# A change to a kernel

A Trainium2 kernel in raw Bass. Each change is traced through the code before it is run; then its result is given, and at the end why.

## The inputs

From the reference program:

~~~python
kernel_name = 'mk_cond_resid_d2_seqx_r2_552d44'
~~~

The reference program's inputs, by name, type and shape:

~~~text
x: float32 [4, 1024, 512]
itok_B_0_15: int32 [4]
itok_B_0_2: int32 [4]
L0_cond_fc1_w: float32 [2048, 512]
L0_cond_fc1_b: float32 [2048]
L0_cond_fc2_w: float32 [384, 2048]
L0_cond_fc2_b: float32 [384]
L0_cond_experts_w: float32 [16, 128, 2048]
L0_cond_experts_b: float32 [16, 128]
L1_cond_W1: float32 [512, 128]
L1_cond_b1: float32 [128]
L1_cond_v: float32 [128]
~~~

## The kernel

This version passes the check below. Parts that the changes do not touch are left out, as marked.

~~~python
import concourse.bass as bass
from concourse import mybir
from contextlib import ExitStack
NB, SEQ, D = 4, 1024, 512
HID, SHARED, PART = 2048, 384, 128
A = 128
P = 128
TT = 512
HC, DC, OC = HID // P, D // P, D // P
CH = SEQ // P
# ... lines 11 to 54 stand in the diff
        rows.append(x1_tasks(s))
    if t == 0 and kind == "loop":
        rows.append(pool_tasks(s))
# ... lines 58 to 98 stand in the diff
    with ctx:
        def sb(name, shape, dt=f32):
            return ctx.enter_context(nc.sbuf_tensor(name, shape, dt))
        def pb(name):
            return ctx.enter_context(nc.psum_tensor(name, [P, 512], f32))
        def sem(name):
            return ctx.enter_context(nc.semaphore(name))
        w1T = sb("w1T", [P, HC, D])
        w2T = sb("w2T", [P, HC, D])
        w1h, w1l = sb("w1h", [P, 2, D], f32r), sb("w1l", [P, 2, D], f32r)
        w2h, w2l = sb("w2h", [P, 2, D], f32r), sb("w2l", [P, 2, D], f32r)
# ... lines 110 to 116 stand in the diff
        W1h, W1l = sb("W1h", [P, DC, A], f32r), sb("W1l", [P, DC, A], f32r)
        Ph, Pl = sb("Ph", [P, CH, P], f32r), sb("Pl", [P, CH, P], f32r)
        Ws = sb("Ws", [P, CH, P], f32r)
        E4 = sb("E4", [P, CH, P], f32r)
# ... lines 121 to 123 left out
        ident = sb("ident", [P, P])
        ones2 = sb("ones2", [P, 2], f32r)
        ones8 = sb("ones8", [CH, P])
        rep = sb("rep", [CH, GROUPS, 32])
        K0, KS, KP, KC = (sb(n, [P, MW]) for n in ("K0", "KS", "KP", "KC"))
        kt = sb("kt", [P, MW])
        TM = sb("TM", [P, MW])
# ... lines 131 to 137 stand in the diff
        F8, G8 = sb("F8", [CH, P + 1]), sb("G8", [CH, P + 1])
        DG = sb("DG", [CH, CH])
        st = sb("st", [P, 2 * CH + 1])
        t88, m0 = sb("t88", [CH, CH]), sb("m0", [CH, P])
# ... lines 142 to 167 stand in the diff
        passed = sem("passed")
# ... lines 169 to 175 stand in the diff
                eng.wait_ge(s, value)
        def wait_used(eng, kind, b, pos):
            eng.wait_ge(bank_read[bank_of(kind, pos)], bank_turn(kind, b, pos) + 1)
        def gate(eng, s, value):
            wait(eng, s, value)
            eng.sem_inc(passed, 1)
# ... lines 182 to 186 left out
        def slot_no(b, t, s):
            return b * 2 * HC + (t * HC + s)
        def tile_before(b, t):
            return b * 2 + (t - 1)
        def batch_of(ap, b):
            return ap[bass.ds(b, 1)]
# ... lines 193 to 248 stand in the diff
            def link(ins):
                steps[0] += 1
                ins.then_inc(gstep, 1)
                pool.wait_ge(gstep, steps[0])
# ... lines 253 to 255 left out
                    out=ap, in_=ap, compare_op=ALU.not_equal if equal else ALU.is_ge, fill=fill,
                    base=k * base, pattern=[[k * coef, count]], channel_multiplier=k * cm)
# ... lines 258 to 272 stand in the diff
                link(nc.gpsimd.memset(tile[:, :], 0.0))
            link(nc.gpsimd.memset(KC[:, :], 0.0))
            for gr in range(GROUPS):
# ... lines 276 to 279 left out
            for gr in range(GROUPS):
                rows = slice(32 * gr, 32 * gr + 32)
# ... lines 282 to 298 left out
            def part(kind, b):
# ... lines 300 to 313 left out
                then(nc.gpsimd.tensor_scalar(kt[:, :], KS[:, :], tyf[:, 2:3], None, ALU.mult))
                then(nc.gpsimd.tensor_scalar(TM[:, :], KP[:, :], tyf[:, 1:2], None, ALU.mult))
                then(nc.gpsimd.tensor_tensor(TM[:, :], TM[:, :], kt[:, :], ALU.add))
# ... lines 317 to 324 stand in the diff
                            nc.gpsimd.tensor_tensor(oo[:, c % OUTS, :], oo[:, c % OUTS, :], xnl[:, c, :].bitcast(f32),
                                                    ALU.add).then_inc(row_sum, 1)
            run(pool, part)
        @block.tensor
        def _(pe):
            def three(ps, ah, al, bh, bl, first, last):
                nc.tensor.matmul(ps, ah, bh, start=first, stop=False)
                nc.tensor.matmul(ps, ah, bl, start=False, stop=False)
# ... lines 333 to 345 stand in the diff
                last.then_inc(fc1_done, 1)
            def fc2(b, t, s):
                ring, S = s % 2, slot_no(b, t, s)
                pe.wait_ge(w2lo, S + 1)
                pe.wait_ge(hlo, S + 1)
                for oc in range(OC):
                    if s == 0:
                        wait(pe, ysum, tile_before(b, t) * OC + (oc + 1))
# ... lines 354 to 371 stand in the diff
                        last = nc.tensor.transpose(bank[:, i * P:(i + 1) * P], x1T[:, i, c * P:(c + 1) * P], ident[:, :])
                elif task[0] == "attn":
                    if kind == "first":
                        pe.wait_ge(W1lo, 1)
                    for dc in range(DC):
                        pe.wait_ge(x1lo, T1 * OC + (dc + 1))
                        last = three(bank[:, :], W1h[:, dc, :], W1l[:, dc, :], xh[1 - t][:, dc, :], xl[1 - t][:, dc, :],
                                     dc == 0, dc == DC - 1)
                elif task[0] == "score":
                    wait_used(pe, kind, b, at(kind, t, ("attn",)))
                    if kind == "first":
                        pe.wait_ge(vz_done, 1)
                    for i in range(CT):
                        last = nc.tensor.matmul(bank[0:CH, 0:P], vz[:, (1 - t) * CT + i, :], th[:, i * P:(i + 1) * P],
                                                start=(i == 0), stop=(i == CT - 1))
                elif task[0] == "stats":
# ... lines 388 to 390 left out
                    last = nc.tensor.matmul(bank[:, 2 * CH:2 * CH + 1], rep[:, :, :].rearrange("c g k -> c (g k)"),
                                            F8[:, P:P + 1], start=True, stop=True)
                elif task[0] == "bc":
                    pe.wait_ge(chain, b * NCHAIN)
                    for i in range(CT):
                        c = task[1] * CT + i
                        last = nc.tensor.matmul(bank[:, i * P:(i + 1) * P], ident[0:CH, c:c + 1].to_broadcast([CH, P]),
                                                m8[:, :], start=True, stop=True)
                elif task[0] == "sums":
                    pe.wait_ge(Elo, b)
                    wait_used(pe, kind, b, at(kind, t, ("xn", CT - 1)))
                    for c in range(CH):
# ... lines 403 to 415 stand in the diff
                        last = nc.tensor.matmul(two, Ws[:, c, :], B1s[:, :], start=False, stop=True)
                elif task[0] == "pool":
                    c = task[1]
                    three(bank[:, :], Ph[:, c, :], Pl[:, c, :], xnh[:, c, :], xnl[:, c, :], True, False)
                    last = nc.tensor.matmul(bank[:, :], Ws[:, c, :], Bs[:, :], start=False, stop=True)
                last.then_inc(job_done, 1)
            def part(kind, b):
# ... lines 423 to 444 stand in the diff
            def hi(out_, in_):
# ... lines 446 to 471 stand in the diff
                    hi(xh[1 - t][:, oc, :], x1T[:, oc, :]).then_inc(x1hi, 1)
                elif task[0] == "xn":
                    if task[1] == 0 and t == 1 and kind == "loop":
                        wait_used(act, kind, b, at(kind, 0, ("pool", CH - 1)))
                    hi(xnh[:, (1 - t) * CT + task[1], :], bank[:, :]).then_inc(xnhi, 1)
                elif task[0] == "attn":
                    nc.scalar.activation(th[:, :], bank[:, :], ACT.Tanh, bias=bcol[:, R_B1:R_B1 + 1]
                                         ).then_inc(bank_read[bank_of(kind, pos)], 1)
                elif task[0] == "expE":
# ... lines 481 to 492 stand in the diff
                    hi(B1s[:, :], bank[:, 0:2]).then_inc(sumhi, 1)
            def part(kind, b):
                for t, s, early, late in BODIES[kind]:
                    if kind != "tail":
                        S, ring = slot_no(b, t, s), s % 2
                        split_w1(kind, b, t, s)
# ... lines 499 to 522 stand in the diff
            def lo(out_, in_, hi_):
                return nc.vector.tensor_tensor(out_, in_, hi_.bitcast(f32), ALU.subtract)
            def task_part(kind, b, t, task, pos):
# ... lines 526 to 551 stand in the diff
                elif task[0] == "x1":
                    oc = task[1]
                    dve.wait_ge(ysum, T1 * OC + (oc + 1))
                    nc.vector.tensor_tensor(x1T[:, oc, :], x1T[:, oc, :], xl[1 - t][:, oc, :].bitcast(f32),
                                            ALU.add).then_inc(x1_done, 1)
                elif task[0] == "x1lo":
                    oc = task[1]
                    dve.wait_ge(x1hi, T1 * OC + (oc + 1))
                    lo(xl[1 - t][:, oc, :], x1T[:, oc, :], xh[1 - t][:, oc, :]).then_inc(x1lo, 1)
                elif task[0] == "xn":
                    c = (1 - t) * CT + task[1]
                    dve.wait_ge(xnhi, T1 * CT + (task[1] + 1))
                    if task[1] == 0 and t == 1 and kind == "loop":
                        dve.wait_ge(row_sum, b * CH)
# ... lines 566 to 573 left out
                elif task[0] == "stats":
                    nc.vector.tensor_copy(st[:, :], bank[:, 0:2 * CH + 1]).then_inc(used, 1)
# ... lines 576 to 578 left out
                elif task[0] == "bc":
# ... lines 580 to 583 left out
                    half = slice(task[1] * TT, (task[1] + 1) * TT)
                    cross = TM[:, P + task[1] * CT:P + (task[1] + 1) * CT]
                    nc.vector.scalar_tensor_tensor(
                        Wf[:, half].rearrange("p (c n) -> p c n", c=CT), bank[:, :].rearrange("p (c n) -> p c n", c=CT),
                        st[:, 2 * CH:2 * CH + 1], cross.unsqueeze(2).to_broadcast([P, CT, P]), ALU.add, ALU.add
# ... lines 589 to 608 stand in the diff
                elif task[0] == "sums1":
# ... lines 610 to 625 stand in the diff
                ins.then_inc(chain, 1)
                dve.wait_ge(chain, b * NCHAIN + (number - NCHAIN))
            def maxima(b):
# ... lines 629 to 631 left out
                nc.vector.tensor_scalar(DG[:, :], ident[0:CH, 0:CH], F8[:, P:P + 1], None, ALU.mult).then_inc(chain, 1)
            def row_maxima(b):
                nc.vector.tensor_tensor(Ef[:, :], st[:, 0:CH], st[:, CH:2 * CH], ALU.subtract).then_inc(chain, 1)
# ... lines 635 to 637 left out
                link(nc.vector.scalar_tensor_tensor(m0[:, :], G8[:, 1:P + 1], TM[0:CH, NP_:NP_ + 1], m0[:, :],
                                                    ALU.add, ALU.max), b, 8)
                link(nc.vector.scalar_tensor_tensor(m0[:, :], F8[:, 0:P], TM[0:CH, NS:NS + 1], m0[:, :],
                                                    ALU.add, ALU.max), b, 9)
# ... lines 642 to 650 stand in the diff
                        nc.vector.tensor_copy(diagonal[:, ::CH + 1], bcol[:, R_V:R_V + 1].to_broadcast([P, CH])
                                              ).then_inc(vz_done, 1)
                    if kind != "tail":
                        S, ring = slot_no(b, t, s), s % 2
                        nxt = (s + 1) % HC
                        dve.wait_ge(w1hi, S + 2)
# ... lines 657 to 689 stand in the diff
    build(nc, *args)
    r = run_bass_kernel_spmd(nc, [arrays], core_ids=[0])
    return r.results[0]["out_x"]
~~~

## The check

Each version is built for the chip and then run in the instruction-level simulator with its race detector on. The run must end, and the outputs must be finite and agree with the reference within bounds. A version can fail by a data race, a semaphore race, a deadlock, NaN or inf, wrong values, a read of memory that it has not written, or a refusal by the build. The simulator fills memory that was never written with NaN and refuses most reads of bytes that still belong to an earlier tile.

## Change 1, to the kernel above

~~~diff
--- before.py
+++ after.py
@@ -11,44 +11,30 @@
 CT = TT // P
 NEG = -1.0e30
 GROUPS = 4
-RAW = 4
 OUTS = 4
+BC = CH // 2
 TRI = slice(0, P)
 CROSS = slice(P, P + CH)
 SEEN = slice(P + CH, P + 2 * CH)
 CNT = slice(P + 2 * CH, P + 3 * CH)
 NS, NP_, NC = P + 3 * CH, P + 3 * CH + 1, P + 3 * CH + 2
 MW = P + 3 * CH + 4
-R_FC1, R_FC2, R_EXP, R_B1, R_V = 0, HC, HC + SHARED // P, HC + SHARED // P + NB, HC + SHARED // P + NB + 1
-NBR = R_V + 1
-BANK = {"x", "w1", "w2", "xn", "attn", "score", "stats", "bc", "sums", "sums1", "den", "pool"}
-LOADED = {"x", "w1", "w2"}
-PROLOGUE = [("x", 0, 0, 0), ("x", 0, 0, 1), ("w1", 0), ("x", 0, 0, 2), ("x", 0, 0, 3), ("w1", 1)]
+R_FC1, R_FC2, R_B1, R_V, R_EXP = 0, HC, HC + SHARED // P, HC + SHARED // P + 1, HC + SHARED // P + 2
+NFIX, NBR = R_EXP, R_EXP + NB
+W1_LOADS = [(0, 1), (1, 2), (2, 4), (4, 8), (8, 12), (12, 16)]
+BANK = {"xn", "attn", "score", "stats", "bc", "sums", "sums1", "den", "pool"}
 def each(kind):
     return [(kind, oc) for oc in range(OC)]
 def x1_tasks(s):
     return {0: ([], each("ysum")), 1: ([], each("x1")), 2: (each("x1lo"), [("xn", 0)]), 3: ([("xn", 1)], [("attn",)]),
             4: ([("xn", 2)], [("xn", 3)]), 5: ([("score",)], [])}.get(s, ([], []))
 def pool_tasks(s):
-    return {6: ([("stats",)], []), 8: ([("bc", 0)], [("bc", 1)]), 9: ([], [("expE",), ("expPW",)]),
-            10: ([("sums",)], [("sums1",)]), 11: ([("den",)], []), 12: ([("pool", 0)], [("pool", 1)]),
-            13: ([("pool", 2)], [("pool", 3)]), 14: ([("pool", 4)], [("pool", 5)]),
+    return {6: ([("stats",)], []), 8: ([("bc", 0)], [("bc", 1)]), 9: ([], [("expE",), ("expPW", 0)]),
+            10: ([("sums",), ("expPW", 1)], [("sums1",)]), 11: ([("den", 0, CH)], []),
+            12: ([("pool", 0)], [("pool", 1)]), 13: ([("pool", 2)], [("pool", 3)]), 14: ([("pool", 4)], [("pool", 5)]),
             15: ([("pool", 6)], [("pool", 7)])}.get(s, ([], []))
 def load_tasks(kind, t, s):
-    x_ = lambda c: ("x", t, 1 - t, c)
-    if kind == "first" and t == 0:
-        w1 = [("w1", s + 2)] if s + 2 < HC else []
-        w2 = {0: [(0, 0), (1, 0), (2, 0), (3, 0)], 3: [(2, 1), (3, 1)]}.get(
-            s, [((s - 1) % 4, 1)] if s < 3 else [(s % 4, s // 4 + 1)] if s < 12 else [])
-        w2 = [("w2", ob, q, 0) for ob, q in w2]
-        late = {12: [x_(0)], 13: [x_(1)], 14: [x_(2)], 15: [x_(3)]}.get(s, [])
-        return w1 + w2[:len(w2) // 2], w2[len(w2) // 2:] + late
-    if t == 0:
-        ex = lambda q: ("w2", OC - 1, q, 0)
-        return {2: ([ex(1)], []), 5: ([], [x_(0)]), 6: ([], [x_(1)]), 7: ([ex(2)], [x_(2)]), 9: ([x_(3)], []),
-                11: ([], [ex(3)])}.get(s, ([], []))
-    return {5: ([], [x_(0)]), 6: ([x_(1)], []), 8: ([x_(2)], []), 10: ([x_(3)], []),
-            12: ([("w2", OC - 1, 0, 1)], [])}.get(s, ([], []))
+    return {5: ([], [("x", 0)]), 6: ([], [("x", 1)]), 7: ([("x", 2)], [("x", 3)])}.get(s, ([], []))
 def slot_tasks(kind, t, s):
     rows = [load_tasks(kind, t, s)]
     if t == 1 or kind == "loop":
@@ -58,41 +44,37 @@
     return sum((r[0] for r in rows), []), sum((r[1] for r in rows), [])
 TAIL_ORDER = [("ysum", 0), ("ysum", 1), ("x1", 0), ("ysum", 2), ("x1", 1), ("x1lo", 0), ("ysum", 3), ("x1", 2),
               ("x1lo", 1), ("x1", 3), ("x1lo", 2), ("x1lo", 3), ("attn",), ("xn", 0), ("score",), ("xn", 1), ("stats",),
-              ("expE",), ("xn", 2), ("xn", 3), ("sums",), ("sums1",), ("bc", 0), ("bc", 1), ("expPW",), ("den",)] + \
-             [("pool", c) for c in range(CH)]
+              ("expE",), ("xn", 2), ("xn", 3), ("bc", 0), ("bc", 1), ("sums",), ("sums1",), ("expPW", 0), ("expPW", 1),
+              ("den", 0, BC)] + [("pool", c) for c in range(BC)] + [("den", BC, CH)] + [("pool", c) for c in range(BC, CH)]
 def body(kind):
-    job = load = len(PROLOGUE) if kind == "first" else 0
+    job = 0
     out = []
     for t, s in [(0, 0)] if kind == "tail" else [(t, s) for t in range(2) for s in range(HC)]:
         rows = []
         for part in ([], TAIL_ORDER) if kind == "tail" else slot_tasks(kind, t, s):
             rows.append([])
             for task in part:
-                rows[-1].append((task, job, load))
+                rows[-1].append((task, job))
                 job += task[0] in BANK
-                load += task[0] in LOADED
         out.append((t, s, *rows))
-    return out, job, load
-FIRST, J0, L0 = body("first")
-LOOP, J, L = body("loop")
-TAIL, _, _ = body("tail")
-assert J % 2 == 0 and L % RAW == 0
+    return out, job
+FIRST, J0 = body("first")
+LOOP, J = body("loop")
+TAIL, _ = body("tail")
 BODIES = {"first": FIRST, "loop": LOOP, "tail": TAIL}
+JB, JB_TAIL = 2, 4
+assert J % JB == 0 and (J0 + (NB - 1) * J) % JB == 0
 def job_of(kind, b, pos):
     return pos if kind == "first" else b * J + (J0 - J + pos)
 def bank_of(kind, pos):
-    return pos % 2 if kind == "first" else (J0 + pos) % 2
+    return pos % JB_TAIL if kind == "tail" else (pos if kind == "first" else J0 + pos) % JB
 def bank_turn(kind, b, pos):
-    return pos // 2 if kind == "first" else b * (J // 2) + ((J0 + pos) // 2 - J // 2)
+    if kind == "tail":
+        return pos // JB_TAIL + ((J0 + (NB - 1) * J) // JB if pos % JB_TAIL < JB else 0)
+    return pos // JB if kind == "first" else b * (J // JB) + ((J0 + pos) // JB - J // JB)
 def at(kind, t, task):
-    return next(pos for tt, _, early, late in BODIES[kind] for k, pos, _ in early + late if tt == t and k == task)
-def at_before(t, task):
-    return at("loop", t, task) - J
-def raw_of(kind, pos):
-    return pos % RAW if kind == "first" else (L0 + pos) % RAW
-def raw_turn(kind, b, pos):
-    return pos // RAW if kind == "first" else b * (L // RAW) + ((L0 + pos) // RAW - L // RAW)
-def build(nc, x, tok_e, tok_t, fc1_w, fc1_b, fc2_w, fc2_b, exp_w, exp_b, W1, b1, v, out):
+    return next(pos for tt, _, early, late in BODIES[kind] for k, pos in early + late if tt == t and k == task)
+def build(nc, x, tok_e, tok_t, fc1_w, fc2_w, exp_w, exp_b, W1, biases, out):
     f32, f32r, i32 = mybir.dt.float32, mybir.dt.float32r, mybir.dt.int32
     ALU, ACT, AX = mybir.AluOpType, mybir.ActivationFunctionType, mybir.AxisListType
     ctx = ExitStack()
@@ -110,7 +92,7 @@
         xh = [sb(f"xh{i}", [P, DC, TT], f32r) for i in range(2)]
         xl = [sb(f"xl{i}", [P, DC, TT], f32r) for i in range(2)]
         x1T = sb("x1T", [P, OC, TT])
-        raw = sb("raw", [P, RAW, 512])
+        raw = sb("raw", [P, DC, TT])
         g = sb("g", [P, 2, TT])
         hh, hl = sb("hh", [P, 2, TT], f32r), sb("hl", [P, 2, TT], f32r)
         xnh, xnl = sb("xnh", [P, CH, D], f32r), sb("xnl", [P, CH, D], f32r)
@@ -131,7 +113,6 @@
         ty = sb("ty", [P, 1], i32)
         tyf = sb("tyf", [P, 4])
         cnti = sb("cnti", [P, 2 * CH], i32)
-        brow = sb("brow", [NBR, P])
         bcol = sb("bcol", [P, NBR])
         vz = sb("vz", [P, CH, CH])
         s8a, s8 = sb("s8a", [CH, P]), sb("s8", [CH, P])
@@ -142,26 +123,30 @@
         mc = sb("mc", [CH, 1])
         m8 = sb("m8", [CH, P])
         Ef = sb("Ef", [P, CH])
+        E1 = sb("E1", [P, GROUPS, 32], f32r)
         rd = sb("rd", [P, CH])
         Pf = x1T[:, 0:2, :].rearrange("p a n -> p (a n)")
         oo = x1T
+        xfull, last_rows = w1T[:, 0:CH, :], w1T[:, CH:2 * CH, :]
         Wf = x1T[:, 2:4, :].rearrange("p a n -> p (a n)")
         yb = [pb(f"y{i}") for i in range(OC)]
         hb = [pb(f"h{i}") for i in range(2)]
-        jb = [pb(f"j{i}") for i in range(2)]
-        raw_in = [sem(f"raw_in{i}") for i in range(RAW)]
+        jb = [pb(f"j{i}") for i in range(JB)] + hb
+        raw_in = [sem(f"raw_in{i}") for i in range(DC)]
+        w1_in = [sem(f"w1_in{i}") for i in range(len(W1_LOADS))]
+        w2_in, exp_in = [sem(f"w2_in{q}") for q in range(4)], [sem(f"exp_in{q}") for q in range(4)]
         bias_in, W1_in, type_in = sem("bias_in"), sem("W1_in"), sem("type_in")
         out_put = [sem(f"out_put{i}") for i in range(OUTS)]
         const_done, mask_done = sem("const_done"), sem("mask_done")
         gstep = sem("gstep")
-        bias_turned, bcol_done, vz_done = sem("bias_turned"), sem("bcol_done"), sem("vz_done")
+        vz_done = sem("vz_done")
         job_done = sem("job_done")
-        bank_read = [sem(f"bank_read{i}") for i in range(2)]
+        bank_read = [sem(f"bank_read{i}") for i in range(JB_TAIL)]
         fc1_done, fc2_done = sem("fc1_done"), sem("fc2_done")
         w1hi, w1lo, w2hi, w2lo = sem("w1hi"), sem("w1lo"), sem("w2hi"), sem("w2lo")
         W1hi, W1lo = sem("W1hi"), sem("W1lo")
         gelu_done, hhi, hlo = sem("gelu_done"), sem("hhi"), sem("hlo")
-        xhi, xnhi = sem("xhi"), sem("xnhi")
+        xhi, xlo, xnhi = sem("xhi"), sem("xlo"), sem("xnhi")
         ysum, x1_done, x1hi, x1lo = sem("ysum"), sem("x1_done"), sem("x1hi"), sem("x1lo")
         chain = sem("chain")
         exp_done = sem("exp_done")
@@ -169,7 +154,7 @@
         Ehi, Elo = sem("Ehi"), sem("Elo")
         PWhi, Plo, Wlo = sem("PWhi"), sem("Plo"), sem("Wlo")
         sumhi = sem("sumhi")
-        rd_done, row_sum = sem("rd_done"), sem("row_sum")
+        rd_done, row_sum, xfull_done = sem("rd_done"), sem("row_sum"), sem("xfull_done")
         NCHAIN, DIAG = 10, 3
         def wait(eng, s, value):
             if not (isinstance(value, int) and value <= 0):
@@ -193,56 +178,70 @@
         block = ctx.enter_context(nc.Block())
         @block.sync
         def _(sp):
-            order = {k: [r[0] for _, _, early, late in BODIES[k] for r in early + late if r[0][0] in LOADED] for k in ("first", "loop")}
-            order["first"] = PROLOGUE + order["first"]
-            def source(task, b):
-                if task[0] == "x":
-                    _, ahead, t, c = task
-                    rows = batch_of(x, (b + ahead) % NB)
-                    return rows[:, t * TT + c * P:t * TT + (c + 1) * P, :].rearrange("o p n -> (o p) n")
-                if task[0] == "w1":
-                    return fc1_w[task[1] * P:(task[1] + 1) * P, :]
-                _, ob, q, ahead = task
-                if ob < OC - 1:
-                    return fc2_w[ob * P:(ob + 1) * P, q * 512:(q + 1) * 512]
-                e = sp.value_load(batch_of(tok_e, (b + ahead) % NB).rearrange("(o n) -> o n", o=1),
-                                  min_val=0, max_val=exp_w.shape[0] - 1)
-                return batch_of(exp_w, e)[:, :, q * 512:(q + 1) * 512].rearrange("o p n -> (o p) n")
-            def load(kind, b, n):
-                slot = raw_of(kind, n)
-                sp.dma_start(raw[:, slot, :], source(order[kind][n], b)).then_inc(raw_in[slot], 16)
-            def follow(kind, b, pos, n):
-                gate(sp, job_done, job_of(kind, b, pos) + 1)
-                if n + RAW < len(order[kind]):
-                    load(kind, b, n + RAW)
-                else:
-                    load("loop", b + 1, n + RAW - len(order[kind]))
+            def load_x(kind, b, t, dc):
+                rows = batch_of(x, (b + t) % NB)
+                gate(sp, xlo, (b * 2 + t) * DC + (dc + 1))
+                sp.dma_start(raw[:, dc, :], rows[:, dc * P:(dc + 1) * P, (1 - t) * TT:(2 - t) * TT].rearrange("o p n -> (o p) n")
+                             ).then_inc(raw_in[dc], 16)
+            def load_expert(e, q):
+                sp.dma_start(w2T[:, 4 * q:4 * q + 4, SHARED:OC * P],
+                             batch_of(exp_w, e)[:, :, 4 * q:4 * q + 4, :].rearrange("o p c n -> (o p) c n")
+                             ).then_inc(exp_in[q], 16)
+            def expert_of(b):
+                return sp.value_load(batch_of(tok_e, b).rearrange("(o n) -> o n", o=1), min_val=0, max_val=exp_w.shape[0] - 1)
             def part(kind, b):
                 if kind != "first":
                     gate(sp, mask_done, b - 1)
                     sp.dma_start(ty[:, :], batch_of(tok_t, b - 1).rearrange("(o n) -> o n", o=1).to_broadcast([P, 1])
                                  ).then_inc(type_in, 16)
                 for t, s, early, late in BODIES[kind]:
-                    for task, pos, n in early + late:
-                        if task[0] in LOADED:
-                            follow(kind, b, pos, n)
+                    if s == 0 and kind != "tail":
+                        for dc in range(DC):
+                            load_x(kind, b, t, dc)
+                    for task, pos in early + late:
                         if task[0] == "pool":
                             c = task[1]
-                            gate(sp, row_sum, b * CH + (c + 1 - CH))
-                            sp.dma_start(batch_of(out, b - 1)[:, c * P:(c + 1) * P, :].rearrange("o p n -> (o p) n"),
-                                         oo[:, c % OUTS, :]).then_inc(out_put[c % OUTS], 16)
-            for n in range(RAW):
-                load("first", 0, n)
-            for n in range(len(PROLOGUE)):
-                follow("first", 0, n, n)
-                if n == 1:
-                    sp.dma_start(x1T[:, 0, :].rearrange("p (c a) -> p c a", c=DC),
-                                 W1.rearrange("(c p) a -> p c a", p=P)).then_inc(W1_in, 16)
+                            rows = last_rows[:, c, :] if kind == "tail" else oo[:, c % OUTS, :]
+                            if kind == "tail":
+                                sp.wait_ge(bank_read[bank_of(kind, pos)], bank_turn(kind, b, pos) + 1)
+                            else:
+                                gate(sp, row_sum, b * CH + (c + 1 - CH))
+                            sp.dma_start(batch_of(out, b - 1)[:, c * P:(c + 1) * P, :].rearrange("o p n -> (o p) n"), rows
+                                         ).then_inc(out_put[c % OUTS], 16)
+                    if t == 1 and s == 0:
+                        e = expert_of((b + 1) % NB)
+                    if t == 1 and s % 4 == 3:
+                        gate(sp, w2lo, slot_no(b, t, s) + 1)
+                        load_expert(e, s // 4)
+            def load_w1(n):
+                lo_, hi_ = W1_LOADS[n]
+                sp.dma_start(w1T[:, lo_:hi_, :], fc1_w[:, lo_:hi_, :]).then_inc(w1_in[n], 16)
+            def load_w2(q):
+                sp.dma_start(w2T[:, 4 * q:4 * q + 4, 0:SHARED], fc2_w[:, 4 * q:4 * q + 4, :]).then_inc(w2_in[q], 16)
+            for dc in range(DC):
+                sp.dma_start(raw[:, dc, :], x[0:1, dc * P:(dc + 1) * P, 0:TT].rearrange("o p n -> (o p) n")
+                             ).then_inc(raw_in[dc], 16)
+                if dc == 0:
+                    load_w1(0)
+            load_w1(1)
+            e = expert_of(0)
+            load_w2(0)
+            load_expert(e, 0)
+            load_w1(2)
+            load_w1(3)
+            for q in range(1, 4):
+                load_w2(q)
+                load_expert(e, q)
+                if q < 3:
+                    load_w1(3 + q)
+            sp.dma_start(x1T[:, 0, :], W1).then_inc(W1_in, 16)
             run(sp, part)
             for i in range(OUTS):
                 sp.wait_ge(out_put[i], 16 * NB * CH // OUTS)
-            for i in range(RAW):
-                sp.wait_ge(raw_in[i], 16 * len([n for n in range(L0 + (NB - 1) * L + RAW) if n % RAW == i]))
+            for i in range(DC):
+                sp.wait_ge(raw_in[i], 16 * (2 * NB + 1))
+            for q in range(4):
+                sp.wait_ge(exp_in[q], 16 * (NB + 1))
         @block.gpsimd
         def _(pool):
             steps = [0]
@@ -258,15 +257,15 @@
             link(nc.gpsimd.memset(ident[:, :], 0.0))
             mark(ident[:, :], -1, P, 1, equal=True, fill=1.0).then_inc(const_done, 1)
             pool.wait_ge(const_done, 1)
-            for r, src in ((R_FC1, fc1_b), (R_FC2, fc2_b), (R_B1, b1), (R_V, v)):
-                pool.dma_start(brow[r:r + src.shape[0] // P, :], src.rearrange("(c p) -> c p", p=P)).then_inc(bias_in, 16)
+            pool.dma_start(bcol[:, 0:NFIX], biases).then_inc(bias_in, 16)
             for b in range(NB):
                 e = pool.value_load(tok_e[b:b + 1].rearrange("(o n) -> o n", o=1), min_val=0, max_val=exp_b.shape[0] - 1)
-                pool.dma_start(brow[R_EXP + b:R_EXP + b + 1, :], batch_of(exp_b, e)).then_inc(bias_in, 16)
+                pool.dma_start(bcol[:, R_EXP + b:R_EXP + b + 1], batch_of(exp_b, e).rearrange("o p -> p o")).then_inc(bias_in, 16)
             link(nc.gpsimd.memset(ones8[:, :], 1.0))
             link(nc.gpsimd.memset(ones2[:, :].bitcast(f32), 1.0))
             link(nc.gpsimd.memset(vz[:, :, :], 0.0))
             link(nc.gpsimd.memset(E4[:, :, :].bitcast(f32), 0.0))
+            link(nc.gpsimd.memset(E1[:, :, :].bitcast(f32), 0.0))
             link(nc.gpsimd.memset(F8[:, :], NEG))
             link(nc.gpsimd.memset(G8[:, :], NEG))
             for tile in (K0, KS, KP):
@@ -317,8 +316,14 @@
                 then(nc.gpsimd.tensor_scalar(kt[:, :], KC[:, :], tyf[:, 3:4], None, ALU.mult))
                 then(nc.gpsimd.tensor_tensor(TM[:, :], TM[:, :], kt[:, :], ALU.add))
                 nc.gpsimd.tensor_tensor(TM[:, :], TM[:, :], K0[:, :], ALU.add).then_inc(mask_done, 1)
+                if kind == "tail":
+                    for c in range(CH):
+                        wait_used(pool, kind, b, at(kind, 0, ("xn", c % CT)) if c >= CT else at(kind, 0, ("xn", 0)))
+                        nc.gpsimd.tensor_tensor(xfull[:, c, :], xnh[:, c, :].bitcast(f32), xnl[:, c, :].bitcast(f32),
+                                                ALU.add).then_inc(xfull_done, 1)
+                    return
                 for t, s, early, late in BODIES[kind]:
-                    for task, pos, _ in early + late:
+                    for task, pos in early + late:
                         if task[0] == "pool":
                             c = task[1]
                             wait_used(pool, kind, b, pos)
@@ -333,13 +338,11 @@
                 return nc.tensor.matmul(ps, al, bh, start=False, stop=last)
             def fc1(kind, b, t, s):
                 ring, S = s % 2, slot_no(b, t, s)
-                if s == 0:
-                    last_chunk = (at(kind, 0, ("x", 0, 1, CT - 1)) if t == 1 else
-                                  PROLOGUE.index(("x", 0, 0, CT - 1)) if kind == "first" else at_before(1, ("x", 1, 0, CT - 1)))
-                    wait_used(pe, kind, b, last_chunk)
                 pe.wait_ge(w1lo, S + 1)
                 wait(pe, gelu_done, S - 1)
                 for dc in range(DC):
+                    if s == 0:
+                        pe.wait_ge(xlo, (b * 2 + t) * DC + (dc + 1))
                     w = slice(dc * P, (dc + 1) * P)
                     last = three(hb[ring][:, :], w1h[:, ring, w], w1l[:, ring, w], xh[t][:, dc, :], xl[t][:, dc, :],
                                  dc == 0, dc == DC - 1)
@@ -354,18 +357,13 @@
                     w = slice(oc * P, (oc + 1) * P)
                     three(yb[oc][:, :], w2h[:, ring, w], w2l[:, ring, w], hh[:, ring, :], hl[:, ring, :],
                           s == 0, s == HC - 1).then_inc(fc2_done, 1)
-            def job(kind, b, t, task, pos, n):
+            def job(kind, b, t, task, pos):
                 if task[0] not in BANK:
                     return
                 bank = jb[bank_of(kind, pos)]
                 T1 = tile_before(b, t)
                 wait(pe, bank_read[bank_of(kind, pos)], bank_turn(kind, b, pos))
-                if task[0] in LOADED:
-                    r = raw_of(kind, n)
-                    pe.wait_ge(raw_in[r], raw_turn(kind, b, n) * 16 + 16)
-                    for i in range(4):
-                        last = nc.tensor.transpose(bank[:, i * P:(i + 1) * P], raw[:, r, i * P:(i + 1) * P], ident[:, :])
-                elif task[0] == "xn":
+                if task[0] == "xn":
                     c = task[1]
                     pe.wait_ge(x1_done, T1 * OC + OC)
                     for i in range(OC):
@@ -403,13 +401,14 @@
                         nc.tensor.matmul(bank[:, :], E4[:, c, :], xnh[:, c, :], start=(c == 0), stop=False)
                         last = nc.tensor.matmul(bank[:, :], E4[:, c, :], xnl[:, c, :], start=False, stop=(c == CH - 1))
                 elif task[0] == "sums1":
-                    for c in range(CH):
-                        last = nc.tensor.matmul(bank[:, 0:2], E4[:, c, :], ones2[:, :], start=(c == 0), stop=(c == CH - 1))
+                    last = nc.tensor.matmul(bank[:, 0:2], E1[:, :, :].rearrange("p g c -> p (g c)"), ones2[:, :],
+                                            start=True, stop=True)
                 elif task[0] == "den":
-                    pe.wait_ge(Plo, b)
-                    pe.wait_ge(Wlo, b)
+                    _, c0, c1 = task
+                    pe.wait_ge(Plo, b * 2 + (c1 // BC - 2))
+                    pe.wait_ge(Wlo, b * 2 + (c1 // BC - 2))
                     wait_used(pe, kind, b, at(kind, t, ("sums1",)))
-                    for c in range(CH):
+                    for c in range(c0, c1):
                         two = bank[:, 2 * c:2 * c + 2]
                         nc.tensor.matmul(two, Ph[:, c, :], ones2[:, :], start=True, stop=False)
                         nc.tensor.matmul(two, Pl[:, c, :], ones2[:, :], start=False, stop=False)
@@ -423,22 +422,17 @@
                 for t, s, early, late in BODIES[kind]:
                     if kind != "tail":
                         fc1(kind, b, t, s)
-                    if kind == "first" and t == 0 and s == 0:
-                        pe.wait_ge(bias_in, 16 * (4 + NB))
-                        nc.tensor.transpose(yb[0][:, 0:NBR], brow[:, :], ident[0:NBR, 0:NBR]).then_inc(bias_turned, 1)
-                    for task, pos, n in early:
-                        job(kind, b, t, task, pos, n)
+                    for task, pos in early:
+                        job(kind, b, t, task, pos)
                     if s > 0:
                         fc2(b, t, s - 1)
                     elif t == 1:
                         fc2(b, 0, HC - 1)
                     elif kind != "first":
                         fc2(b - 1, 1, HC - 1)
-                    for task, pos, n in late:
-                        job(kind, b, t, task, pos, n)
+                    for task, pos in late:
+                        job(kind, b, t, task, pos)
             pe.wait_ge(const_done, 1)
-            for n, task in enumerate(PROLOGUE):
-                job("first", 0, 0, task, n, n)
             run(pe, part)
         @block.scalar
         def _(act):
@@ -446,26 +440,27 @@
                 return nc.scalar.activation(out_, in_, ACT.Copy)
             def split_w1(kind, b, t, s):
                 nxt, S1 = (s + 1) % HC, slot_no(b, t, s + 1)
-                if kind == "first" and t == 0 and nxt:
-                    wait_used(act, kind, b, PROLOGUE.index(("w1", nxt)) if nxt < 2 else at(kind, 0, ("w1", nxt)))
+                first_use = [lo_ for lo_, _ in W1_LOADS]
+                if kind == "first" and t == 0 and nxt in first_use:
+                    act.wait_ge(w1_in[first_use.index(nxt)], 16)
                 wait(act, fc1_done, S1 - 1)
                 hi(w1h[:, nxt % 2, :], w1T[:, nxt, :]).then_inc(w1hi, 1)
             def split_w2(kind, b, t, s):
                 if t == 0 and s % 4 == 0:
-                    if kind == "loop" and s == 0:
-                        wait_used(act, kind, b, at_before(1, ("w2", OC - 1, 0, 1)))
-                    else:
-                        wait_used(act, kind, b, at(kind, 0, ("w2", OC - 1, s // 4, 0)))
+                    if kind == "first":
+                        act.wait_ge(w2_in[s // 4], 16)
+                    act.wait_ge(exp_in[s // 4], b * 16 + 16)
                 wait(act, fc2_done, (slot_no(b, t, s) - 2) * OC + OC)
                 hi(w2h[:, s % 2, :], w2T[:, s, :]).then_inc(w2hi, 1)
             def task_part(kind, b, t, task, pos):
                 T1 = tile_before(b, t)
                 bank = jb[bank_of(kind, pos)]
-                if task[0] in ("x", "xn", "attn", "sums", "sums1"):
+                if task[0] in ("xn", "attn", "sums", "sums1"):
                     act.wait_ge(job_done, job_of(kind, b, pos) + 1)
                 if task[0] == "x":
-                    _, _, tt, c = task
-                    hi(xh[tt][:, :, c * P:(c + 1) * P], bank[:, :].rearrange("p (d n) -> p d n", d=DC)).then_inc(xhi, 1)
+                    dc = task[1]
+                    act.wait_ge(raw_in[dc], (b * 2 + t) * 16 + 32)
+                    hi(xh[1 - t][:, dc, :], raw[:, dc, :]).then_inc(xhi, 1)
                 elif task[0] == "x1":
                     oc = task[1]
                     act.wait_ge(x1_done, T1 * OC + (oc + 1))
@@ -481,12 +476,14 @@
                     act.wait_ge(chain, b * NCHAIN + (DIAG + 1 - NCHAIN))
                     nc.scalar.activation(Ef[:, :], Ef[:, :], ACT.Exp).then_inc(exp_done, 1)
                 elif task[0] == "expPW":
-                    wait_used(act, kind, b, at(kind, t, ("bc", 1)))
+                    h = task[1]
+                    wait_used(act, kind, b, at(kind, t, ("bc", h)))
+                    half, cs = slice(h * TT, (h + 1) * TT), slice(h * BC, (h + 1) * BC)
                     for tile in (Pf, Wf):
-                        nc.scalar.activation(tile, tile, ACT.Exp).then_inc(exp_done, 1)
+                        nc.scalar.activation(tile[:, half], tile[:, half], ACT.Exp).then_inc(exp_done, 1)
                     for i, (part_, full) in enumerate(((Ph, Pf), (Ws, Wf))):
-                        act.wait_ge(exp_done, b * 3 - 1 + i)
-                        hi(part_[:, :, :].rearrange("p c n -> p (c n)"), full).then_inc(PWhi, 1)
+                        act.wait_ge(exp_done, b * 5 + (2 * h + i - 3))
+                        hi(part_[:, cs, :].rearrange("p c n -> p (c n)"), full[:, half]).then_inc(PWhi, 1)
                 elif task[0] == "sums":
                     hi(Bs[:, :], bank[:, :]).then_inc(sumhi, 1)
                 elif task[0] == "sums1":
@@ -499,24 +496,24 @@
                         act.wait_ge(fc1_done, S + 1)
                         wait(act, hlo, S - 1)
                         if kind == "first" and t == 0 and s == 0:
-                            act.wait_ge(bcol_done, 1)
+                            act.wait_ge(bias_in, 16 * (1 + NB))
                         nc.scalar.activation(g[:, ring, :], hb[ring][:, :], ACT.Gelu,
                                              bias=bcol[:, R_FC1 + s:R_FC1 + s + 1]).then_inc(gelu_done, 1)
                         wait(act, fc2_done, (S - 2) * OC + OC)
                         act.wait_ge(gelu_done, S + 1)
                         hi(hh[:, ring, :], g[:, ring, :]).then_inc(hhi, 1)
-                        if kind != "first" or t == 1:
-                            split_w2(kind, b, t, s)
-                    for task, pos, _ in early + late:
+                        split_w2(kind, b, t, s)
+                    if kind == "first" and t == 0 and s == HC // 2:
+                        act.wait_ge(W1_in, 16)
+                        hi(W1h[:, :, :].rearrange("p c a -> p (c a)"), x1T[:, 0, :]).then_inc(W1hi, 1)
+                    for task, pos in early + late:
                         task_part(kind, b, t, task, pos)
-                    if kind == "first" and t == 0:
-                        split_w2(kind, b, t, s)
-            for n, task in enumerate(PROLOGUE):
-                task_part("first", 0, 0, task, n)
-            wait_used(act, "first", 0, PROLOGUE.index(("w1", 0)))
-            hi(w1h[:, 0, :], w1T[:, 0, :]).then_inc(w1hi, 1)
-            act.wait_ge(W1_in, 16)
-            hi(W1h[:, :, :].rearrange("p c a -> p (c a)"), x1T[:, 0, :]).then_inc(W1hi, 1)
+            for dc in range(DC):
+                act.wait_ge(raw_in[dc], 16)
+                hi(xh[0][:, dc, :], raw[:, dc, :]).then_inc(xhi, 1)
+                if dc == 0:
+                    act.wait_ge(w1_in[0], 16)
+                    hi(w1h[:, 0, :], w1T[:, 0, :]).then_inc(w1hi, 1)
             run(act, part)
         @block.vector
         def _(dve):
@@ -526,26 +523,20 @@
                 T1 = tile_before(b, t)
                 bk = bank_of(kind, pos)
                 bank, used = jb[bk], bank_read[bk]
-                if task[0] in ("w1", "w2", "score", "stats", "bc", "den", "pool"):
+                if task[0] in ("score", "stats", "bc", "den", "pool"):
                     dve.wait_ge(job_done, job_of(kind, b, pos) + 1)
                 if task[0] == "x":
-                    _, _, tt, c = task
-                    in_prologue = kind == "first" and pos < len(PROLOGUE)
-                    dve.wait_ge(xhi, c + 1 if in_prologue else b * 2 * CT + ((t + 1) * CT + c + 1))
-                    where = (slice(None), slice(None), slice(c * P, (c + 1) * P))
-                    lo(xl[tt][where], bank[:, :].rearrange("p (d n) -> p d n", d=DC), xh[tt][where]).then_inc(used, 1)
-                elif task[0] == "w1":
-                    nc.vector.tensor_copy(w1T[:, task[1], :], bank[:, :]).then_inc(used, 1)
-                elif task[0] == "w2":
-                    _, ob, q, _ = task
-                    nc.vector.tensor_copy(w2T[:, 4 * q:4 * q + 4, ob * P:(ob + 1) * P],
-                                          bank[:, :].rearrange("p (d n) -> p d n", d=4)).then_inc(used, 1)
+                    dc = task[1]
+                    dve.wait_ge(xhi, (b * 2 + t) * DC + (DC + dc + 1))
+                    lo(xl[1 - t][:, dc, :], raw[:, dc, :], xh[1 - t][:, dc, :]).then_inc(xlo, 1)
                 elif task[0] == "ysum":
                     oc = task[1]
                     bias = (bcol[:, R_FC2 + oc:R_FC2 + oc + 1] if oc < OC - 1 else
                             bcol[:, bass.ds(b + (R_EXP + t - 1), 1)])
                     if t == 1 and kind == "loop":
                         dve.wait_ge(out_put[oc], b * (16 * CH // OUTS))
+                    if kind == "first":
+                        dve.wait_ge(W1lo, 1)
                     dve.wait_ge(fc2_done, T1 * HC * OC + ((HC - 1) * OC + oc + 1))
                     nc.vector.scalar_tensor_tensor(x1T[:, oc, :], yb[oc][:, :], bias, xh[1 - t][:, oc, :].bitcast(f32),
                                                    ALU.add, ALU.add).then_inc(ysum, 1)
@@ -589,20 +580,25 @@
                     ).then_inc(used, 1)
                 elif task[0] == "expE":
                     diagonal = E4[:, :, :].rearrange("p c n -> p (c n)")
-                    dve.wait_ge(exp_done, b * 3 - 2)
+                    dve.wait_ge(exp_done, b * 5 - 4)
+                    nc.vector.tensor_copy(E1[:, 0:GROUPS - 1, 0:CH], Ef[:, :].unsqueeze(1).to_broadcast([P, GROUPS - 1, CH]))
                     for gr in range(GROUPS - 1):
                         last = nc.vector.tensor_copy(diagonal[:, 32 * gr:32 * gr + (CH - 1) * (P + 1) + 1:P + 1], Ef[:, :])
                     last.then_inc(Ehi, 1)
                     dve.wait_ge(Ehi, b)
                     gr = GROUPS - 1
+                    lo(E1[:, gr, 0:CH], Ef[:, :], E1[:, 0, 0:CH])
                     lo(diagonal[:, 32 * gr:32 * gr + (CH - 1) * (P + 1) + 1:P + 1], Ef[:, :],
                        diagonal[:, 0:(CH - 1) * (P + 1) + 1:P + 1]).then_inc(Elo, 1)
                 elif task[0] == "expPW":
-                    dve.wait_ge(PWhi, b * 2 - 1)
-                    lo(Pl[:, :, :].rearrange("p c n -> p (c n)"), Pf, Ph[:, :, :].rearrange("p c n -> p (c n)")).then_inc(Plo, 1)
-                    dve.wait_ge(PWhi, b * 2)
-                    third = Ws[64:96, :, :].rearrange("p c n -> p (c n)")
-                    lo(third, Wf[64:96, :], third).then_inc(Wlo, 1)
+                    h = task[1]
+                    half, cs = slice(h * TT, (h + 1) * TT), slice(h * BC, (h + 1) * BC)
+                    dve.wait_ge(PWhi, b * 4 + (2 * h - 3))
+                    lo(Pl[:, cs, :].rearrange("p c n -> p (c n)"), Pf[:, half], Ph[:, cs, :].rearrange("p c n -> p (c n)")
+                       ).then_inc(Plo, 1)
+                    dve.wait_ge(PWhi, b * 4 + (2 * h - 2))
+                    third = Ws[64:96, cs, :].rearrange("p c n -> p (c n)")
+                    lo(third, Wf[64:96, half], third).then_inc(Wlo, 1)
                 elif task[0] == "sums":
                     dve.wait_ge(sumhi, b * 2 - 1)
                     lo(Bs[32:64, :], bank[32:64, :], Bs[32:64, :]).then_inc(used, 1)
@@ -610,16 +606,22 @@
                     dve.wait_ge(sumhi, b * 2)
                     lo(B1s[32:64, :], bank[32:64, 0:2], B1s[32:64, :]).then_inc(used, 1)
                 elif task[0] == "den":
-                    nc.vector.tensor_tensor(rd[:, :], bank[:, 0:2 * CH].rearrange("p (c k) -> p c k", k=2)[:, :, 0],
-                                            TM[:, CNT], ALU.mult).then_inc(used, 1)
+                    cs = slice(task[1], task[2])
+                    nc.vector.tensor_tensor(rd[:, cs], bank[:, 2 * task[1]:2 * task[2]].rearrange("p (c k) -> p c k", k=2)[:, :, 0],
+                                            TM[:, CNT][:, cs], ALU.mult).then_inc(used, 1)
                     wait_used(dve, kind, b, pos)
-                    nc.vector.reciprocal(rd[:, :], rd[:, :]).then_inc(rd_done, 1)
+                    nc.vector.reciprocal(rd[:, cs], rd[:, cs]).then_inc(rd_done, 1)
                 elif task[0] == "pool":
                     c = task[1]
-                    if c >= OUTS:
+                    if c >= OUTS and kind != "tail":
                         dve.wait_ge(out_put[c % OUTS], b * (16 * CH // OUTS) + 16 * (c // OUTS - CH // OUTS))
-                    if c == 0:
-                        dve.wait_ge(rd_done, b)
+                    if c == 0 or kind == "tail" and c == BC:
+                        dve.wait_ge(rd_done, b + c // BC)
+                    if kind == "tail":
+                        dve.wait_ge(xfull_done, c + 1)
+                        nc.vector.scalar_tensor_tensor(last_rows[:, c, :], bank[:, :], rd[:, c:c + 1], xfull[:, c, :],
+                                                       ALU.mult, ALU.add).then_inc(used, 1)
+                        return
                     nc.vector.scalar_tensor_tensor(oo[:, c % OUTS, :], bank[:, :], rd[:, c:c + 1], xnh[:, c, :].bitcast(f32),
                                                    ALU.mult, ALU.add).then_inc(used, 1)
             def link(ins, b, number):
@@ -642,9 +644,6 @@
                 nc.vector.tensor_scalar(m8[:, :], m0[:, :], mc[:, :], -1.0, ALU.max, ALU.mult).then_inc(chain, 1)
             def part(kind, b):
                 for t, s, early, late in BODIES[kind]:
-                    if kind == "first" and t == 0 and s == 0:
-                        dve.wait_ge(bias_turned, 1)
-                        nc.vector.tensor_copy(bcol[:, :], yb[0][:, 0:NBR]).then_inc(bcol_done, 1)
                     if kind == "first" and t == 1 and s == 0:
                         dve.wait_ge(const_done, 2)
                         diagonal = vz[:, :, :].rearrange("p c n -> p (c n)")
@@ -657,33 +656,42 @@
                         lo(w1l[:, nxt % 2, :], w1T[:, nxt, :], w1h[:, nxt % 2, :]).then_inc(w1lo, 1)
                         dve.wait_ge(hhi, S + 1)
                         lo(hl[:, ring, :], g[:, ring, :], hh[:, ring, :]).then_inc(hlo, 1)
-                        if kind != "first" or t == 1:
-                            split_w2(S, s)
-                    for task, pos, _ in early + late:
+                        split_w2(S, s)
+                    if kind == "first" and t == 0 and s == HC // 2:
+                        dve.wait_ge(W1hi, 1)
+                        lo(W1l[:, :, :].rearrange("p c a -> p (c a)"), x1T[:, 0, :], W1h[:, :, :].rearrange("p c a -> p (c a)")
+                           ).then_inc(W1lo, 1)
+                    for task, pos in early + late:
                         task_part(kind, b, t, task, pos)
-                    if kind == "first" and t == 0:
-                        split_w2(S, s)
             def split_w2(S, s):
                 dve.wait_ge(w2hi, S + 1)
                 lo(w2l[:, s % 2, :], w2T[:, s, :], w2h[:, s % 2, :]).then_inc(w2lo, 1)
-            for n, task in enumerate(PROLOGUE):
-                task_part("first", 0, 0, task, n)
-            dve.wait_ge(w1hi, 1)
-            lo(w1l[:, 0, :], w1T[:, 0, :], w1h[:, 0, :]).then_inc(w1lo, 1)
-            dve.wait_ge(W1hi, 1)
-            lo(W1l[:, :, :].rearrange("p c a -> p (c a)"), x1T[:, 0, :], W1h[:, :, :].rearrange("p c a -> p (c a)")
-               ).then_inc(W1lo, 1)
+            for dc in range(DC):
+                dve.wait_ge(xhi, dc + 1)
+                lo(xl[0][:, dc, :], raw[:, dc, :], xh[0][:, dc, :]).then_inc(xlo, 1)
+                if dc == 0:
+                    dve.wait_ge(w1hi, 1)
+                    lo(w1l[:, 0, :], w1T[:, 0, :], w1h[:, 0, :]).then_inc(w1lo, 1)
             run(dve, part)
-_INS = ["x", "itok_B_0_15", "itok_B_0_2", "L0_cond_fc1_w", "L0_cond_fc1_b", "L0_cond_fc2_w", "L0_cond_fc2_b",
-        "L0_cond_experts_w", "L0_cond_experts_b", "L1_cond_W1", "L1_cond_b1", "L1_cond_v"]
 def kernel(**inputs):
     import numpy as np
     import concourse.bacc as bacc
     from concourse.bass_utils import run_bass_kernel_spmd
+    by = {name: np.asarray(a) for name, a in inputs.items()}
+    columns = lambda a: a.reshape(-1, P).T
+    fc1_w = by["L0_cond_fc1_w"].reshape(HC, P, DC, P).transpose(3, 0, 2, 1).reshape(P, HC, D)
+    fc2_w = by["L0_cond_fc2_w"].reshape(SHARED, HC, P).transpose(2, 1, 0)
+    exp_w = by["L0_cond_experts_w"].reshape(-1, PART, HC, P).transpose(0, 3, 2, 1)
+    laid_out = {
+        "x": by["x"].transpose(0, 2, 1), "itok_B_0_15": by["itok_B_0_15"], "itok_B_0_2": by["itok_B_0_2"],
+        "fc1_w": fc1_w, "fc2_w": fc2_w, "experts_w": exp_w, "experts_b": by["L0_cond_experts_b"],
+        "W1": by["L1_cond_W1"].reshape(DC, P, A).transpose(1, 0, 2).reshape(P, DC * A),
+        "biases": np.concatenate([columns(by[n]) for n in ("L0_cond_fc1_b", "L0_cond_fc2_b", "L1_cond_b1", "L1_cond_v")], 1),
+    }
     nc = bacc.Bacc("TRN2", target_bir_lowering=False, num_devices=1)
     arrays, args = {}, []
-    for name in _INS:
-        a = np.ascontiguousarray(inputs[name])
+    for name, a in laid_out.items():
+        a = np.ascontiguousarray(a)
         arrays[f"in_{name}"] = a
         args.append(nc.dram_tensor(f"in_{name}", a.shape, mybir.dt.from_np(a.dtype), kind="ExternalInput").ap())
     args.append(nc.dram_tensor("out_x", (NB, SEQ, D), mybir.dt.float32, kind="ExternalOutput").ap())
~~~

### Trace

1. The hunks, in order.
 - Constants: `RAW` goes. `BC`, `W1_LOADS` and `NFIX` are new, and the bias columns are reordered. `LOADED` and `PROLOGUE` go.
 - Task tables: x, w1 and w2 no longer take job banks; `expPW` and `den` are split in halves for the tail; the tail order changes.
 - Bank arithmetic: `JB=2`, and 4 in the tail, where `hb` joins `jb`.
 - SBUF: `raw` becomes `[P, DC, TT]`, `E1` is added, `brow` goes, and `xfull`/`last_rows` alias `w1T`.
 - SP: pre-transposed loads, with `xlo`, `w2lo`, `row_sum` and `bank_read` as gates.
 - Pool: biases go straight to `bcol`, and the tail builds `xfull`.
 - PE, ACT, DVE: the waits follow, and `sums1` becomes one matmul.
 - Host: layout transposes.

2. Space. `raw` stays 4*512 fp32 per partition. `E1` adds 512 bytes and `brow` removed 512. PSUM is 4+2+2 = 8 banks; `jb` only reuses `hb`. Nothing grows.

3. Host layouts. `fc1_w` goes from [s,j,dc,p] to [p,s,dc,j]; stationary slice `dc*P..` of `w1T[p,s]` needs fc1[s*128+j, dc*128+p], which matches. `fc2_w` becomes (p,hc,n) and `exp_w` (E,p,hc,n), filling columns 0:384 and 384:512 of `w2T`. x becomes (b,d,seq), so `raw[:,dc,:]` is d-chunk by 512 positions. The bias columns are 16+3+1+1 = 21 = `NFIX`, in the order R_FC1, R_FC2, R_B1, R_V. `W1` is [P,512], as `x1T[:,0,:]` needs. The argument order matches `build`.

4. Does the x pipeline count correctly? The prologue leaves `xlo` = 4. First, t=0: SP gates on `dc+1` and loads half 1; ACT waits `raw_in` 32; DVE waits `xhi` 4+dc+1; `xlo` reaches 8. `fc1` at t=1 waits 4+dc+1, as it should. At b=3, t=1, ACT waits 7*16+32 = 144 = 9*16, and the final SP wait is 16*(2*4+1) = 144. One load per `raw_in` is in flight, because the gate needs the DVE read, which itself waits on ACT's.

5. Can `xh[1-t]` be overwritten at slot 5 while still read? After the fill's own `lo`, its readers are fc1 of the previous tile, `ysum`, `x1lo` and PE's `attn`. ACT's own `attn` task at slot 3 waits `job_done`. The Trainium skill's TensorE page says matmuls start and complete in program order, so fc1 is covered too. PE's attn waited on `x1lo`, which covers the DVE readers. DVE's `xl` write waits on `xhi`, after that ACT step. In first, t=0, `xh[1]` has no earlier reader. Closed.

6. Weights. First uses are [0,1,2,4,8,12], and ACT waits `w1_in[index]` there; SP issues all six loads (0, 1, 2, 3, then 4 and 5 at q=1,2). DVE reads after `w1hi`. Experts: at t=1, s=3, SP gates on `w2lo` slot+1, so rows 0..3 are finished by DVE and, through `w2hi`, by ACT. ACT waits `exp_in[q]` at b*16+16; the end total is 16*5. Here `e` is loaded at t=1, s=0 for batch b+1, before its first use at s=3.

7. Biases. Who guards `bcol` with `bias_turned` gone? Five DMAs raise `bias_in` to 80, and the first gelu waits 16*(1+4). DVE's readers (vz, ysum at t=1) come after `hhi` of earlier slots, hence after gelu. The exp_b column is a [P,1] DMA from contiguous words, and the destination names each element once.

8. `W1` sits in `x1T[:,0,:]`. ACT reads it at s=8 after `W1_in`, and DVE's lo raises `W1lo`. The first `ysum` write waits `W1lo`, and PE's attn waits it as well. No overwrite.

9. Banks. The loop has 6+14+6 = 26 jobs and first has 6; 6+3*26 = 84, so banks 0 and 1 each have 42 uses, and tail turns there are 42 + pos//4. Banks 2 and 3 start at 0. Does `score` at pos 2 write `hb[0]` while ACT still reads it? Before the late tasks PE runs `fc2(b-1,1,15)`, which waits `hlo` for the last slot, so both gelus are over. Tail positions run attn 0 … sums 9, sums1 10, den 11, pools 12-15, den 16, pools 17-20; each bank's next writer waits the preceding reader's increment, so no increment can substitute for another.

10. expPW and den counts. `exp_done` rises 5 per batch: expE to 5b-4, then 5b-3, 5b-2, 5b-1, 5b, exactly the values waited for with h and i in 0,1. `PWhi` rises 4: DVE waits 4b-3, 4b-2, 4b-1, 4b. `Plo` and `Wlo` rise 2: a loop den with c1=8 waits 2b, the tail halves 2b-1 and 2b. `rd_done` is 3 after the loop, and the tail waits 4 at c=0 and 5 at c=4. The lines that write Pf and part of the bc task are left out; the printed Wf line uses the same half.

11. `E1`. Old `sums1` summed `E4` over c, where column 32g+c holds Ef only at chunk c; so output row 32g+c is sum of Ef[:,c]. `E1[:, g, c]` gives that in one matmul. Zeros come from the pool memset, ordered by `const_done` 2 as DVE enters first, t=1; the left-out lines bear on where that count is raised. Does the lo read group 0 stale? DVE waits `Ehi` on a later DVE copy, a semaphore wait of the kind the VectorE page asks for. PE reads after `Elo`, which follows the `E1` lo. The next batch's write comes after DVE's sums1, which waited `sumhi`.

12. Tail rows. Pool writes `xfull` (w1T 0:8) after tail `xn` use. The last reader of `w1T[:,0]` is split_w1 at slot 15 on ACT and DVE; tail xn follows both on those engines, through `xnhi`, then `bank_read`. Chunks 4..7 wait their own xn; 0..3 belong to the earlier t=1. DVE waits `xfull_done` c+1 and writes `last_rows[:,c]`, whose last reads were at slot 7+c, so by slot 14. SP waits that bank's read before sending. All operands are SBUF for Pool; DVE has one PSUM input. `out_put` reaches 128.

13. Deadlock. In loop slot 9 ACT runs expE, then expPW 0, before slot 10's `sums`; DVE has the same order, so each wait has its producer earlier. In the tail bc precedes sums; PE's bc needs the chain begun at score and finished at stats, and the last read of its bank. SP issues t=1 x loads after the t=0 pool outputs, while ACT needs them only at slot 5.

14. Weighing. No printed count disagrees, and no reader is unguarded. The riskiest new access is the tail's reuse of `hb` and `w1T`; `pe.wait_ge(hlo, S + 1)` in the last fc2 and the `xn` waits close it. The residual risk is in left-out lines and the builder's view of the [P,1] bias DMA. The forecast is a pass.

Verdict before the run: it passes the check (chance of passing: 84 in 100).

### Result

The version passed the check.

## Why change 1 passed

A near version read memory that it had not written, or went out of bounds:

~~~text
RuntimeError: Attempt to read data for sbuf tensor E1 (id: 58) accessed memory that's partially uninitialized
~~~

From that version to this one:

~~~diff
--- before.py
+++ after.py
@@ -266,4 +266,5 @@
             link(nc.gpsimd.memset(vz[:, :, :], 0.0))
             link(nc.gpsimd.memset(E4[:, :, :].bitcast(f32), 0.0))
+            link(nc.gpsimd.memset(E1[:, :, :].bitcast(f32), 0.0))
             link(nc.gpsimd.memset(F8[:, :], NEG))
             link(nc.gpsimd.memset(G8[:, :], NEG))
~~~

The easiest place to break is `E1`, the new stationary operand of `sums1`. It is declared `[P, GROUPS, 32]`, 4*32 = 128 columns per partition, but `expE` writes only `0:CH` of each group: the copy fills groups 0 to 2 and the `lo` fills group 3. That is 4*8 = 32 columns, so 96 are never written by the vector engine. `sums1` nevertheless passes the whole `E1[:, :, :].rearrange("p g c -> p (g c)")`.

`link(nc.gpsimd.memset(E1[:, :, :].bitcast(f32), 0.0))` supplies the other 96. The near version differs by exactly this line, and its message names `E1` as "partially uninitialized", which fits 32 written columns out of 128. The message does not name the reading instruction; it is likely the `sums1` matmul, the only printed read of full groups. The deciding rule comes from the check: a version can fail by a read of memory that it has not written.

The order also holds. The vector engine passes `dve.wait_ge(const_done, 2)` before its first write to `E1`, and the tensor engine reads after `pe.wait_ge(Elo, b)` in `sums`, whose increment follows the `E1` `lo`. The line that raises `const_done` to 2 is left out. What stale columns would do on a chip is not run.

The trace in hindsight. The forecast was right. Step 11 decided it: it traced `E1` to the pool memset, though it did not count that 96 of 128 columns depend on that line.

Step 1 is false in "`expPW` and `den` are split in halves for the tail": `expPW` is split in the loop too, `("expPW", 0)` in slot 9 and `("expPW", 1)` in slot 10, as step 10 itself counts. Only `den` is whole in the loop, `("den", 0, CH)`. The other printed counts recompute, among them 26 jobs, 42 uses, 144 and 128.

Steps 10, 11 and 12 leaned on left-out lines: the Pf write, the raising of `const_done`, and the `xn` release. The pass settles these for the build and the simulator, as it does the doubt over the bias DMA.

To carry over. When a matmul's stationary operand becomes a new padded buffer such as `E1`, count the columns that the compute writes against the columns that the matmul reads, and find the memset that covers the rest before the first read.
